# A change to a kernel

A Trainium2 kernel in Tile for eight cores. Each change is traced through the code before it is run; then its result is given, and at the end why.

## The inputs

From the reference program:

~~~python
kernel_name = 'mk_seq_postln_d1_jaxref_r8_eb6085'
_drawn_inputs = setup_float32
def setup_float32(seed: int=0):
    np.random.seed(seed)
    _w = jnp.asarray
    def _L0_attn_setup():
        import jax, jax.numpy as jnp
        import numpy as np
        MAX_DIST = 8
        GUIDANCE_WEIGHT = 0.4
        EPS_MAG = 1e-06
        EPS_COS = 1e-08
        EPS_WSUM = 1e-08
        key = jax.random.key(0)
        k1, k2 = jax.random.split(key)
        embeddings = jax.random.normal(k1, (4, 256, 128), dtype=jnp.float32)
        guidance_trajectories = jax.random.normal(k2, (64, 128), dtype=jnp.float32)
        return {'embeddings': embeddings, 'guidance_trajectories': guidance_trajectories}
    _L0_attn_in = _L0_attn_setup()
    def _L0_ffn_setup():
        import jax, jax.numpy as jnp
        import numpy as np
        B, S, D, F, E = (4, 256, 128, 512, 8)
        LN_EPS = 1e-05
        key = jax.random.key(0)
        ks = jax.random.split(key, 6)
        sc = 0.02
        return {'x': jax.random.normal(ks[0], (B, S, D), dtype=jnp.float32), 'Wr': jax.random.normal(ks[1], (D, E), dtype=jnp.float32) * sc, 'br': jnp.zeros((E,), jnp.float32), 'ln_g': jnp.ones((D,), jnp.float32), 'ln_b': jnp.zeros((D,), jnp.float32), 'W1': jax.random.normal(ks[2], (E, D, F), dtype=jnp.float32) * sc, 'b1': jnp.zeros((E, F), jnp.float32), 'W2': jax.random.normal(ks[3], (E, F, D), dtype=jnp.float32) * sc, 'b2': jnp.zeros((E, D), jnp.float32)}
    _L0_ffn_in = _L0_ffn_setup()
    _d = {'L0_attn_embeddings': _L0_attn_in['embeddings'], 'L0_attn_guidance_trajectories': _L0_attn_in['guidance_trajectories'], 'L0_ffn_Wr': _L0_ffn_in['Wr'], 'L0_ffn_br': _L0_ffn_in['br'], 'L0_ffn_ln_g': _L0_ffn_in['ln_g'], 'L0_ffn_ln_b': _L0_ffn_in['ln_b'], 'L0_ffn_W1': _L0_ffn_in['W1'], 'L0_ffn_b1': _L0_ffn_in['b1'], 'L0_ffn_W2': _L0_ffn_in['W2'], 'L0_ffn_b2': _L0_ffn_in['b2']}
    _x0 = _d['L0_attn_embeddings']
    _d['L0_attn_embeddings'] = jax.random.normal(jax.random.fold_in(jax.random.key(0), 1), (16, 256, 128), dtype=_x0.dtype)
    del _x0
    return _d
def setup_float32(seed=0):
    import zlib
    import numpy as np
    out = dict(_drawn_inputs(seed))
    spreads = {'L0_ffn_br': (0.0, 0.376),
     'L0_ffn_ln_g': (1.0, 0.6),
     'L0_ffn_ln_b': (0.0, 0.8),
     'L0_ffn_b1': (0.0, 0.8),
     'L0_ffn_b2': (0.0, 0.463)}
    factors = {'L0_ffn_Wr': 2.717, 'L0_ffn_W1': 4.831, 'L0_ffn_W2': 3.854}
    for name, (base, spread) in spreads.items():
        noise = np.random.default_rng([zlib.crc32(name.encode()), seed]).standard_normal(out[name].shape)
        drawn = base * np.exp(spread * noise) if base else spread * noise
        out[name] = jnp.asarray(drawn.astype(out[name].dtype))
    for name, factor in factors.items():
        out[name] = (out[name] * factor).astype(out[name].dtype)
    return out
def setup_inputs():
    return {k: jnp.asarray(v).astype(jnp.bfloat16) for k, v in setup_float32(0).items()}
~~~

## The kernel

This version passes the check below.

~~~python
import numpy as np
import ml_dtypes
from concourse import mybir
import concourse.bass as bass
from concourse.libnrt import logical_to_physical_core_id, PhysicalAddress, get_dma_mask_from_physical
F32 = mybir.dt.float32
BF = mybir.dt.bfloat16
U32 = mybir.dt.uint32
ACT = mybir.ActivationFunctionType
ALU = mybir.AluOpType
AX = mybir.AxisListType
def input_shard_spec():
    return {"L0_attn_embeddings": (("core_a", "core_b", "hbm"), None, None)}
def _consts():
    bf = ml_dtypes.bfloat16
    at = np.zeros((256, 256), np.float32)
    rs = np.ones(256, np.float32)
    for s in range(1, 256):
        w = min(s, 8)
        rs[s] = 10.0 * (w - 1) if w > 1 else 10.0
        for k in range(w):
            at[s - w + k, s] = (w - 1) + 9 * k if w > 1 else 1.0
    a = at.reshape(128, 2, 128, 2).transpose(0, 1, 3, 2).reshape(128, 512).astype(bf)
    cf = (1e-8 * rs.reshape(128, 2)).astype(np.float32)
    cf = np.concatenate([cf, np.arange(128, dtype=np.float32)[:, None], np.zeros((128, 1), np.float32)], 1)
    return a, cf
MASK_ON_EVAC = (0, 1, 2)
ORDER = (0, 3, 4, 1, 5, 2, 6, 7)
UNITS = ((0, 0), (3, 0), (0, 1), (3, 1), (4, 0), (1, 0), (4, 1), (1, 1), (5, 0), (5, 1), (2, 0), (6, 0), (2, 1), (6, 1), (7, 0), (7, 1))
AHEAD = 3
def kernel(tc, ins, outs):
    nc = tc.nc
    x, g = ins["L0_attn_embeddings"], ins["L0_attn_guidance_trajectories"]
    out = outs[0]
    V, S, T, P = nc.vector, nc.scalar, nc.tensor, nc.gpsimd
    at_np, cf_np = _consts()
    at_d = nc.inline_tensor(at_np, name="at")
    cf_d = nc.inline_tensor(cf_np, name="cf")
    E = mybir.EngineType
    with (
        tc.sbuf_pool(name="k", bufs=1) as k,
        tc.sbuf_pool(name="w", bufs=2) as w,
        tc.sbuf_pool(name="hsp", bufs=6) as hsp,
        tc.sbuf_pool(name="xmp", bufs=8) as xmp,
        tc.psum_pool(name="pa", bufs=7) as pa,
        tc.psum_pool(name="py", bufs=1) as py,
    ):
        gsb = k.tile([64, 128], BF, name="gsb")
        nc.sync.dma_start(out=gsb[:], in_=g[:, :])
        xt = k.tile([128, 2, 2, 128], BF, name="xt")
        nc.sync.dma_start(out=xt[:], in_=x.rearrange("b (p j) d -> p b j d", j=2))
        warm = k.tile([128, 2], F32, name="warm")
        V.memset(warm[:], 0.0)
        S.activation(warm[:, 1:2], warm[:, 0:1], ACT.Exp)
        wr = k.tile([128, 8], BF, name="wr")
        nc.sync.dma_start(out=wr[:], in_=ins["L0_ffn_Wr"][:, :])
        atb = k.tile([128, 512], BF, name="atb")
        nc.sync.dma_start(out=atb[:], in_=at_d[:])
        lg = k.tile([128, 2], BF, name="lg")
        nc.sync.dma_start(out=lg[:, 0:1], in_=ins["L0_ffn_ln_g"].rearrange("(p o) -> p o", o=1))
        nc.sync.dma_start(out=lg[:, 1:2], in_=ins["L0_ffn_ln_b"].rearrange("(p o) -> p o", o=1))
        w1 = k.tile([128, 8, 512], BF, name="w1")
        w2 = k.tile([128, 8, 4, 128], BF, name="w2")
        b1 = k.tile([1, 8, 512], BF, name="b1")
        for q in range(2):
            nc.sync.dma_start(out=w1[:, 4 * q:4 * q + 4, :], in_=ins["L0_ffn_W1"][4 * q:4 * q + 4].rearrange("e d f -> d e f"))
            if q == 0:
                nc.sync.dma_start(out=b1[:], in_=ins["L0_ffn_b1"].rearrange("(o e) f -> o e f", o=1))
        cf = k.tile([128, 4], F32, name="cf_sb")
        nc.sync.dma_start(out=cf[:], in_=cf_d[:])
        brb = k.tile([128, 8], BF, name="brb")
        nc.sync.dma_start(out=brb[:], in_=ins["L0_ffn_br"].rearrange("(o e) -> o e", o=1).broadcast_to([128, 8]))
        b2 = k.tile([8, 128], BF, name="b2")
        nc.sync.dma_start(out=b2[:], in_=ins["L0_ffn_b2"][:, :])
        for q in range(2):
            nc.sync.dma_start(out=w2[:, 4 * q:4 * q + 4], in_=ins["L0_ffn_W2"][4 * q:4 * q + 4].rearrange("e (p c) d -> p e c d", c=4))
        at = atb[:].rearrange("p (a j q) -> p a j q", a=2, j=2)
        epsr, iotap = cf[:, 0:2], cf[:, 2:3]
        ones = k.tile([128, 128], BF, name="ones")
        ident_t = k.tile([128, 128], BF, name="ident")
        shift_t = k.tile([128, 128], BF, name="shift")
        nident_t = k.tile([128, 128], BF, name="nident")
        ident, shift, nident = ident_t[:], shift_t[:], nident_t[:]
        mh = k.tile([128, 8], F32, name="mh")
        xTs = k.tile([128, 2, 2, 132], BF, name="xTs")
        xn = k.tile([128, 2, 2, 128], BF, name="xn")
        every = k.tile([128, 2, 8, 256], BF, name="every")
        junk = k.tile([128, 1024], F32, name="junk")
        gss = k.tile([64, 2], F32, name="gss")
        gn = k.tile([64, 128], BF, name="gn")
        gw = k.tile([128, 2, 72], BF, name="gw")
        gT = k.tile([128, 64], BF, name="gT")
        g4 = k.tile([64, 137], BF, name="g4")
        cw = k.tile([128, 8], F32, name="cw")
        xws = k.tile([128, 2, 2, 8], F32, name="xws")
        brf = k.tile([128, 8], F32, name="brf")
        mm = k.tile([128, 128], BF, name="mm")
        lgf = k.tile([128, 2], F32, name="lgf")
        wp = k.tile([128, 8, 512], BF, name="wp")
        yb = py.tile([128, 4, 128], F32, name="yb")
        D = [dict() for _ in range(2)]
        def warmup(n):
            wm = pa.tile([128, 512], F32, name="wm", tag="A")
            for _ in range(n):
                T.matmul(wm[:, 0:128], lhsT=ones[:], rhs=ones[:], start=True, stop=True, skip_group_check=True)
        def setup():
            V.memset(ones[:], 1.0)
            P.affine_select(ident, ones[:], pattern=[[-1, 128]], compare_op=ALU.is_equal, fill=0.0, base=0, channel_multiplier=1)
            V.tensor_scalar(nident, ident, -1.0, None, ALU.mult)
            P.affine_select(shift, ones[:], pattern=[[-1, 128]], compare_op=ALU.is_equal, fill=0.0, base=-1, channel_multiplier=1)
            P.memset(mh[:], -0.5)
            V.memset(xTs[:, :, 0, 128:132], 0.0)
            V.memset(xn[:, :, :, 0], 1.0)
            V.memset(g4[:, 128:129], 0.0)
        def gss_():
            V.scalar_tensor_tensor(junk[0:64, 0:128], gsb[:], 1.0, gsb[:], ALU.mult, ALU.mult, accum_out=gss[:, 0:1])
            V.tensor_scalar(gss[:, 0:1], gss[:, 0:1], 1e-16, None, ALU.max)
            P.tensor_tensor(gss[:, 1:2], gss[:, 0:1], mh[0:64, 0:1], ALU.pow)
        def front(h):
            d = D[h]
            d["pd"] = pd = pa.tile([128, 512], F32, name="pd", tag="A")
            d["dif"] = dif = pd[:, 0:256].rearrange("p (j d) -> p j d", j=2)
            T.matmul(dif, lhsT=nident, rhs=xt[:, h], start=True, stop=False, skip_group_check=True)
            for j in range(2):
                T.matmul(dif[:, j], lhsT=(shift if j else ident), rhs=xt[:, h, 1 - j, :], start=False, stop=True, skip_group_check=True)
            pt = pa.tile([128, 1024], BF, name="pt", tag="A")
            for j in range(2):
                T.transpose(pt[:, 128 * j:128 * j + 128], xt[:, h, j, :], ident)
            d["ss"] = ss = w.tile([128, 2], F32, name="ss")
            S.activation(junk[:, 256 * h:256 * h + 128], dif[:, 0], ACT.Square, accum_out=ss[:, 0:1])
            S.activation(junk[:, 256 * h + 128:256 * h + 256], dif[:, 1], ACT.Square, accum_out=ss[:, 1:2])
            V.tensor_copy(xTs[:, h, :, 0:128], pt[:, 0:256].rearrange("p (j q) -> p j q", j=2))
            sc = w.tile([128, 2], F32, name="sc")
            V.tensor_scalar(sc[:], ss[:], 1e-19, None, ALU.max)
            d["iv"] = iv = w.tile([128, 2], F32, name="iv")
            P.tensor_tensor(iv[:], sc[:], mh[:, 0:2], ALU.pow)
        def gprep():
            V.tensor_scalar(gn[:], gsb[:], gss[:, 1:2], 2.0, ALU.mult, ALU.mult)
            ptg = pa.tile([128, 1024], BF, name="ptg", tag="A")
            T.transpose(ptg[:, 0:64], gn[:], ident[0:64, 0:64])
            T.transpose(ptg[:, 64:128], gsb[:], ident[0:64, 0:64])
            V.tensor_copy(gw[:, 0, 0:64], ptg[:, 0:64])
            S.mul(gw[:, 1, 0:64], ptg[:, 0:64], -1.0)
            S.copy(gT[:], ptg[:, 64:128])
            V.tensor_copy(gw[:, 0, 64:72], wr[:])
            V.tensor_scalar(gw[:, 1, 64:72], wr[:], -1.0, None, ALU.mult)
        def gprep3():
            psg = pa.tile([128, 512], F32, name="psg", tag="A")
            T.matmul(psg[0:64, 0:8], lhsT=gT[:], rhs=wr[:], start=True, stop=True, skip_group_check=True)
            T.matmul(psg[:, 16:24], lhsT=ones[:], rhs=wr[:], start=True, stop=True, skip_group_check=True)
            for b in range(2):
                for j in range(2):
                    T.matmul(psg[:, 32 + 16 * b + 8 * j:40 + 16 * b + 8 * j], lhsT=xTs[:, b, j, 0:128], rhs=wr[:], start=True, stop=True, skip_group_check=True)
            V.tensor_scalar(g4[:, 0:128], gsb[:], 0.4, None, ALU.mult)
            V.tensor_scalar(g4[:, 129:137], psg[0:64, 0:8], 0.4, None, ALU.mult)
            V.tensor_scalar(cw[:], psg[:, 16:24], -1.0, None, ALU.mult)
            S.copy(xws[:].rearrange("p b j e -> p (b j e)"), psg[:, 32:64])
        def mprep():
            P.tensor_copy(lgf[:], lg[:])
            P.tensor_scalar(mm[:], ident, lgf[:, 0:1], None, ALU.mult)
            P.tensor_scalar(mm[0:1, :], ones[0:1, :], lgf[0:1, 0:1], -1.0, ALU.mult, ALU.mult)
            P.tensor_copy(mm[:, 0:1], lg[:, 1:2])
            P.tensor_copy(brf[:], brb[:])
        def wprep(i):
            e = ORDER[i]
            pw = pa.tile([128, 512], F32, name="pw", tag="A")
            T.matmul(pw[:], lhsT=mm[:], rhs=w1[:, e, :], start=True, stop=False)
            T.matmul(pw[:], lhsT=ident[0:1, :], rhs=b1[:, e, :], start=False, stop=True)
            if i % 2:
                S.copy(wp[:, e, :], pw[:])
            else:
                V.tensor_copy(wp[:, e, :], pw[:])
        def attn(h):
            d = D[h]
            dif, pd, ss, iv = d["dif"], d["pd"], d["ss"], d["iv"]
            dots = pd[:, 256:400].rearrange("p (j c) -> p j c", j=2)
            for j in range(2):
                hi = xTs[:, h, 1, 0:128] if j == 0 else xTs[:, h, 0, 1:129]
                T.matmul(dots[:, j], lhsT=hi, rhs=gw[:, 0, :], start=True, stop=False, skip_group_check=True)
                T.matmul(dots[:, j], lhsT=xTs[:, h, j, 0:128], rhs=gw[:, 1, :], start=False, stop=True, skip_group_check=True)
            inv = w.tile([128, 2], F32, name="inv")
            V.scalar_tensor_tensor(inv[:], ss[:], 1e-12, iv[:], ALU.is_gt, ALU.mult)
            mag = w.tile([128, 2], F32, name="mag")
            V.tensor_tensor(mag[:], ss[:], iv[:], ALU.mult)
            nm = w.tile([128, 2], F32, name="nm")
            V.tensor_reduce(nm[:], dots[:, :, 0:64], AX.X, ALU.max, negate=True)
            bi = w.tile([128, 2], F32, name="bi")
            V.tensor_tensor(bi[:], nm[:], inv[:], ALU.mult)
            c = w.tile([128, 2], F32, name="c")
            S.activation(c[:], mag[:], ACT.Tanh, scale=2.0)
            ex = w.tile([128, 2, 64], F32, name="ex")
            den = w.tile([128, 2], F32, name="den")
            for j in range(2):
                S.activation(ex[:, j], dots[:, j, 0:64], ACT.Exp, bias=bi[:, j:j + 1], scale=inv[:, j:j + 1], accum_out=den[:, j:j + 1])
            cs = w.tile([128, 2], F32, name="cs")
            V.scalar_tensor_tensor(cs[:], c[:], 0.6, inv[:], ALU.mult, ALU.mult)
            cn = w.tile([128, 2, 137], BF, name="cn")
            V.tensor_scalar(cn[:, 0, 0:128], dif[:, 0], cs[:, 0:1], None, ALU.mult)
            S.activation(cn[:, 1, 0:128], dif[:, 1], ACT.Copy, scale=cs[:, 1:2])
            P.tensor_copy(cn[:, :, 128], c[:])
            V.tensor_tensor(cn[:, :, 129:137], dots[:, :, 64:72], cs[:].rearrange("p (j o) -> p j o", o=1).broadcast_to([128, 2, 8]), ALU.mult)
            rd = w.tile([128, 2], F32, name="rd")
            V.reciprocal(rd[:], den[:])
            Q = w.tile([128, 2, 64], BF, name="Q")
            for j in range(2):
                V.tensor_scalar(Q[:, j], ex[:, j], rd[:, j:j + 1], c[:, j:j + 1], ALU.mult, ALU.mult)
            yield
            pn = pa.tile([128, 512], F32, name="pn", tag="A")
            num = pn[:, 0:274].rearrange("p (j c) -> p j c", j=2)
            paq = pa.tile([128, 512], F32, name="paq", tag="A")
            first = True
            for j in range(2):
                for a in range(2):
                    T.matmul(num[:, j], lhsT=at[:, a, j], rhs=cn[:, a], start=first, stop=False, skip_group_check=True)
                    first = False
            for a in range(2):
                T.matmul(paq[0:64, 0:256], lhsT=Q[:, a], rhs=at[:, a].rearrange("p j q -> p (j q)"), start=(a == 0), stop=(a == 1))
            aq = w.tile([64, 2, 128], BF, name="aq")
            S.copy(aq[:], paq[0:64, 0:256].rearrange("p (j q) -> p j q", j=2))
            yield
            for j in range(2):
                T.matmul(num[:, j], lhsT=aq[:, j], rhs=g4[:], start=False, stop=True, skip_group_check=True)
            rw = w.tile([128, 2], F32, name="rw")
            V.tensor_tensor(rw[:], num[:, :, 128], epsr, ALU.max)
            V.reciprocal(rw[:], rw[:])
            z = w.tile([128, 2, 128], F32, name="z")
            zw = w.tile([128, 2, 8], F32, name="zw")
            st = w.tile([128, 2, 6], F32, name="st")
            mv = w.tile([128, 2, 2], F32, name="mv")
            for j in range(2):
                V.scalar_tensor_tensor(z[:, j], num[:, j, 0:128], rw[:, j:j + 1], xt[:, h, j, :], ALU.mult, ALU.add)
            for j in range(2):
                V.bn_stats(st[:, j], z[:, j])
            for j in range(2):
                V.bn_aggr(mv[:, j], st[:, j])
            vv = w.tile([128, 2, 2], F32, name="vv")
            V.tensor_scalar(vv[:, 0], mv[:, :, 1], 1e-5, None, ALU.add)
            V.tensor_scalar(vv[:, 1], mv[:, :, 1], 1.0 + 1e-5, 1e-10, ALU.mult, ALU.add)
            rr = w.tile([128, 2, 2], F32, name="rr")
            P.tensor_tensor(rr[:, 0], vv[:, 0], mh[:, 0:2], ALU.pow)
            P.tensor_tensor(rr[:, 1], vv[:, 1], mh[:, 0:2], ALU.pow)
            d["x1"] = x1 = w.tile([128, 2, 128], F32, name="x1")
            for j in range(2):
                P.tensor_scalar(x1[:, j], z[:, j], mv[:, j, 0:1], rr[:, 0, j:j + 1], ALU.subtract, ALU.mult)
            for j in range(2):
                V.scalar_tensor_tensor(zw[:, j], num[:, j, 129:137], rw[:, j:j + 1], xws[:, h, j], ALU.mult, ALU.add)
            for j in range(2):
                V.scalar_tensor_tensor(zw[:, j], cw[:], mv[:, j, 0:1], zw[:, j], ALU.mult, ALU.add)
            lo = w.tile([128, 2, 8], F32, name="lo")
            for j in range(2):
                V.scalar_tensor_tensor(lo[:, j], zw[:, j], rr[:, 0, j:j + 1], brf[:], ALU.mult, ALU.add)
            m8 = w.tile([128, 2, 8], F32, name="m8")
            x8 = w.tile([128, 2, 8], U32, name="x8")
            for j in range(2):
                V.max(m8[:, j], lo[:, j])
            for j in range(2):
                V.max_index(x8[:, j], m8[:, j], lo[:, j])
            xi = w.tile([128, 2], BF, name="xi")
            V.tensor_copy(xi[:], x8[:, :, 0])
            nb = w.tile([128, 1], F32, name="nb")
            V.scalar_tensor_tensor(nb[:], mv[:, 0, 0:1], -1.0, rr[:, 1, 0:1], ALU.mult, ALU.mult)
            S.activation(xn[:, h, 0, 1:128], z[:, 0, 1:128], ACT.Identity, scale=rr[:, 1, 0:1], bias=nb[:])
            V.tensor_scalar(xn[:, h, 1, 1:128], z[:, 1, 1:128], mv[:, 1, 0:1], rr[:, 1, 1:2], ALU.subtract, ALU.mult)
            yield
            pmi = pa.tile([128, 512], F32, name="pmi", tag="A")
            for j in range(2):
                T.matmul(pmi[:, 128 * j:128 * j + 128], lhsT=xi[:, j:j + 1].broadcast_to([128, 128]), rhs=ident, start=True, stop=True, skip_group_check=True)
            pxn = pa.tile([128, 1024], BF, name="pxn", tag="A")
            for j in range(2):
                T.transpose(pxn[:, 128 * j:128 * j + 128], xn[:, h, j], ident)
            d["xnT"] = xnT = w.tile([128, 256], BF, name="xnT")
            S.copy(xnT[:], pxn[:, 0:256])
            d["mis"] = mis = w.tile([128, 256], BF, name="mis")
            S.copy(mis[:], pmi[:, 0:256])
            d["msk"] = msk = {}
            for e in ORDER:
                m = xmp.tile([128, 256], BF, name="m")
                msk[e] = m
                if e == ORDER[0]:
                    V.tensor_scalar(m[:], pmi[:, 0:256], float(e), None, ALU.is_equal)
                elif e == ORDER[1]:
                    V.scalar_tensor_tensor(m[:], mis[:], float(e), xnT[:], ALU.is_equal, ALU.mult)
                else:
                    V.tensor_scalar(m[:], mis[:], float(e), None, ALU.is_equal)
                    if e not in MASK_ON_EVAC:
                        P.tensor_tensor(m[:], m[:], xnT[:], ALU.mult)
                if e == ORDER[2]:
                    d["ohT"] = ohT = w.tile([8, 256], BF, name="ohT")
                    V.tensor_scalar(ohT[:], mis[0:8, :], iotap[0:8], None, ALU.is_equal)
            ngm = w.tile([128, 2], F32, name="ngm")
            V.tensor_scalar(ngm[:], m8[:, :, 0], -1.0, None, ALU.mult)
            el = w.tile([128, 2, 8], F32, name="el")
            gd = w.tile([128, 2], F32, name="gd")
            for j in range(2):
                S.activation(el[:, j], lo[:, j], ACT.Exp, bias=ngm[:, j:j + 1], accum_out=gd[:, j:j + 1])
            d["gate"] = gate = w.tile([128, 2], F32, name="gate")
            V.reciprocal(gate[:], gd[:])
            yield
        def ffn(h):
            d = D[h]
            xnT, msk, ohT = d["xnT"], d["msk"], d["ohT"]
            y = yb[:, 2 * h:2 * h + 2]
            hs = {}
            def second(i):
                e, u = UNITS[i]
                last = i == len(UNITS) - 1
                for j in range(2):
                    for c2 in range(2):
                        T.matmul(y[:, j], lhsT=hs[i][:, c2, 128 * j:128 * j + 128], rhs=w2[:, e, 2 * u + c2, :], start=False, stop=(last and c2 == 1), skip_group_check=True)
            for i, (e, u) in enumerate(UNITS):
                m = msk[e]
                ev = e in MASK_ON_EVAC
                src = xnT if ev else m
                hp = pa.tile([128, 2, 256], F32, name="hp", tag="A")
                for c2 in range(2):
                    T.matmul(hp[:, c2], lhsT=wp[:, e, 2 * u + c2::4], rhs=src[:], start=True, stop=True, skip_group_check=True)
                hs[i] = hsp.tile([128, 2, 256], BF, name="hs")
                if ev:
                    V.scalar_tensor_tensor(hs[i][:], hp[:], 0.0, m[:].rearrange("p (o t) -> p o t", o=1).broadcast_to([128, 2, 256]), ALU.max, ALU.mult)
                else:
                    S.activation(hs[i][:], hp[:], ACT.Relu)
                if i == AHEAD - 1:
                    for j in range(2):
                        T.matmul(y[:, j], lhsT=ohT[:, 128 * j:128 * j + 128], rhs=b2[:], start=(h == 0 and j == 0), stop=False, skip_group_check=True)
                if i >= AHEAD:
                    second(i - AHEAD)
                yield
            for i in range(len(UNITS) - AHEAD, len(UNITS)):
                second(i)
        def tail(h):
            d = D[h]
            y = yb[:, 2 * h:2 * h + 2]
            x2 = w.tile([128, 2, 128], F32, name="x2")
            st2 = w.tile([128, 2, 6], F32, name="st2")
            mv2 = w.tile([128, 2, 2], F32, name="mv2")
            for j in range(2):
                V.scalar_tensor_tensor(x2[:, j], y[:, j], d["gate"][:, j:j + 1], d["x1"][:, j], ALU.mult, ALU.add)
            for j in range(2):
                V.bn_stats(st2[:, j], x2[:, j])
            for j in range(2):
                V.bn_aggr(mv2[:, j], st2[:, j])
            v3 = w.tile([128, 2], F32, name="v3")
            V.tensor_scalar(v3[:], mv2[:, :, 1], 1e-5, None, ALU.add)
            r3 = w.tile([128, 2], F32, name="r3")
            P.tensor_tensor(r3[:], v3[:], mh[:, 0:2], ALU.pow)
            nb3 = w.tile([128, 2], F32, name="nb3")
            V.scalar_tensor_tensor(nb3[:], mv2[:, :, 0], -1.0, r3[:], ALU.mult, ALU.mult)
            V.tensor_scalar(every[:, h, 0, 0:128], x2[:, 0], mv2[:, 0, 0:1], r3[:, 0:1], ALU.subtract, ALU.mult)
            S.activation(every[:, h, 0, 128:256], x2[:, 1], ACT.Identity, scale=r3[:, 1:2], bias=nb3[:, 1:2])
        ov = out.rearrange("(r b) (p j) d -> p b r (j d)", r=8, j=2)
        def send(h):
            with tc.collective(replica_groups=[list(range(8))], shared_outs=[every[:, h]], sems=1, alternate_barrier_sems=bool(h)) as cc:
                recv = cc.sems[0]
                for arm in tc.SwitchCoreId([mybir.EngineType.Pool], n=128):
                    lgc = arm.logical
                    r = lgc % 8
                    tgt = logical_to_physical_core_id(lgc - r, 0, trn_type="TRN2")
                    pa_ = PhysicalAddress.from_phys(tgt)
                    if r:
                        mask = get_dma_mask_from_physical(arm.pa.phys, tgt)
                        cc.remote_dma(every[:, h, r, :], every[:, h, 0, :], remote_sem=recv, pid=pa_.pnc, routing_id=pa_.rid, dma_engine_mask=mask)
                    else:
                        cc.wait_entry_barrier(synchronizes=[every[:, h]])
                        cc.wait_inc(recv, 16 * 3 + 8 * 4, acquire=[every[:, h]])
            nc.sync.dma_start(out=ov[:, h], in_=every[:, h])
        with tc.manual_schedule(engines={E.PE, E.Pool}):
            setup()
            warmup(16)
            gss_()
            front(0)
            gprep()
            front(1)
            mprep()
            P.memset(every[:, :, 1:, :], 0.0)
            a0, a1 = attn(0), attn(1)
            next(a0)
            gprep3()
            next(a1)
            for i in range(3):
                wprep(i)
            next(a0)
            wprep(3)
            next(a1)
            wprep(4)
            next(a0)
            wprep(5)
            wprep(6)
            next(a1)
            wprep(7)
            next(a0)
            f0 = ffn(0)
            for _ in range(5):
                next(f0)
            next(a1)
            for _ in f0:
                pass
            tail(0)
            for _ in ffn(1):
                pass
        send(0)
        tail(1)
        send(1)
~~~

## The check

Each version is built for the chip and then run in the instruction-level simulator with its race detector on. The run must end, and the outputs must be finite and agree with the reference within bounds. A version can fail by a data race, a semaphore race, a deadlock, NaN or inf, wrong values, a read of memory that it has not written, or a refusal by the build. The simulator fills memory that was never written with NaN and refuses most reads of bytes that still belong to an earlier tile. Tile gives a tile its slot at its first write; tiles of one tag take their slots in the order in which the code first writes them, while other ready work may be reordered; a deadlock over slots is found when the kernel is built.

## Change 1, to the kernel above

~~~diff
--- before.py
+++ after.py
@@ -10,7 +10,8 @@
 ALU = mybir.AluOpType
 AX = mybir.AxisListType
 def input_shard_spec():
-    return {"L0_attn_embeddings": (("core_a", "core_b", "hbm"), None, None)}
+    ax = ("core_a", "core_b", "hbm")
+    return {"L0_attn_embeddings": (ax, None, None), "L0_ffn_W1": (ax, None, None), "L0_ffn_b1": (ax, None)}
 def _consts():
     bf = ml_dtypes.bfloat16
     at = np.zeros((256, 256), np.float32)
@@ -41,7 +42,7 @@
         tc.sbuf_pool(name="k", bufs=1) as k,
         tc.sbuf_pool(name="w", bufs=2) as w,
         tc.sbuf_pool(name="hsp", bufs=6) as hsp,
-        tc.sbuf_pool(name="xmp", bufs=8) as xmp,
+        tc.sbuf_pool(name="xmp", bufs=16) as xmp,
         tc.psum_pool(name="pa", bufs=7) as pa,
         tc.psum_pool(name="py", bufs=1) as py,
     ):
@@ -50,28 +51,24 @@
         xt = k.tile([128, 2, 2, 128], BF, name="xt")
         nc.sync.dma_start(out=xt[:], in_=x.rearrange("b (p j) d -> p b j d", j=2))
         warm = k.tile([128, 2], F32, name="warm")
-        V.memset(warm[:], 0.0)
-        S.activation(warm[:, 1:2], warm[:, 0:1], ACT.Exp)
         wr = k.tile([128, 8], BF, name="wr")
         nc.sync.dma_start(out=wr[:], in_=ins["L0_ffn_Wr"][:, :])
-        atb = k.tile([128, 512], BF, name="atb")
-        nc.sync.dma_start(out=atb[:], in_=at_d[:])
         lg = k.tile([128, 2], BF, name="lg")
         nc.sync.dma_start(out=lg[:, 0:1], in_=ins["L0_ffn_ln_g"].rearrange("(p o) -> p o", o=1))
         nc.sync.dma_start(out=lg[:, 1:2], in_=ins["L0_ffn_ln_b"].rearrange("(p o) -> p o", o=1))
-        w1 = k.tile([128, 8, 512], BF, name="w1")
-        w2 = k.tile([128, 8, 4, 128], BF, name="w2")
-        b1 = k.tile([1, 8, 512], BF, name="b1")
-        for q in range(2):
-            nc.sync.dma_start(out=w1[:, 4 * q:4 * q + 4, :], in_=ins["L0_ffn_W1"][4 * q:4 * q + 4].rearrange("e d f -> d e f"))
-            if q == 0:
-                nc.sync.dma_start(out=b1[:], in_=ins["L0_ffn_b1"].rearrange("(o e) f -> o e f", o=1))
+        w1 = k.tile([128, 512], BF, name="w1")
+        nc.sync.dma_start(out=w1[:], in_=ins["L0_ffn_W1"].rearrange("o d f -> d (o f)"))
+        b1 = k.tile([1, 512], BF, name="b1")
+        nc.sync.dma_start(out=b1[:], in_=ins["L0_ffn_b1"][:, :])
+        atb = k.tile([128, 512], BF, name="atb")
+        nc.sync.dma_start(out=atb[:], in_=at_d[:])
         cf = k.tile([128, 4], F32, name="cf_sb")
         nc.sync.dma_start(out=cf[:], in_=cf_d[:])
         brb = k.tile([128, 8], BF, name="brb")
         nc.sync.dma_start(out=brb[:], in_=ins["L0_ffn_br"].rearrange("(o e) -> o e", o=1).broadcast_to([128, 8]))
         b2 = k.tile([8, 128], BF, name="b2")
         nc.sync.dma_start(out=b2[:], in_=ins["L0_ffn_b2"][:, :])
+        w2 = k.tile([128, 8, 4, 128], BF, name="w2")
         for q in range(2):
             nc.sync.dma_start(out=w2[:, 4 * q:4 * q + 4], in_=ins["L0_ffn_W2"][4 * q:4 * q + 4].rearrange("e (p c) d -> p e c d", c=4))
         at = atb[:].rearrange("p (a j q) -> p a j q", a=2, j=2)
@@ -97,6 +94,8 @@
         mm = k.tile([128, 128], BF, name="mm")
         lgf = k.tile([128, 2], F32, name="lgf")
         wp = k.tile([128, 8, 512], BF, name="wp")
+        wmine = k.tile([128, 512], BF, name="wmine")
+        nrow = k.tile([1, 128], BF, name="nrow")
         yb = py.tile([128, 4, 128], F32, name="yb")
         D = [dict() for _ in range(2)]
         def warmup(n):
@@ -105,45 +104,58 @@
                 T.matmul(wm[:, 0:128], lhsT=ones[:], rhs=ones[:], start=True, stop=True, skip_group_check=True)
         def setup():
             V.memset(ones[:], 1.0)
+            V.memset(warm[:], 0.0)
+            S.activation(warm[:, 1:2], warm[:, 0:1], ACT.Exp)
             P.affine_select(ident, ones[:], pattern=[[-1, 128]], compare_op=ALU.is_equal, fill=0.0, base=0, channel_multiplier=1)
-            V.tensor_scalar(nident, ident, -1.0, None, ALU.mult)
             P.affine_select(shift, ones[:], pattern=[[-1, 128]], compare_op=ALU.is_equal, fill=0.0, base=-1, channel_multiplier=1)
             P.memset(mh[:], -0.5)
+            P.memset(every[:, 1, 1:6, :], 0.0)
+            V.tensor_scalar(nident, ident, -1.0, None, ALU.mult)
             V.memset(xTs[:, :, 0, 128:132], 0.0)
             V.memset(xn[:, :, :, 0], 1.0)
             V.memset(g4[:, 128:129], 0.0)
+            V.memset(nrow[:], -1.0)
+            V.memset(every[:, 0, 1:6, :], 0.0)
         def gss_():
             V.scalar_tensor_tensor(junk[0:64, 0:128], gsb[:], 1.0, gsb[:], ALU.mult, ALU.mult, accum_out=gss[:, 0:1])
             V.tensor_scalar(gss[:, 0:1], gss[:, 0:1], 1e-16, None, ALU.max)
             P.tensor_tensor(gss[:, 1:2], gss[:, 0:1], mh[0:64, 0:1], ALU.pow)
-        def front(h):
+            V.tensor_copy(gw[:, 0, 64:72], wr[:])
+            V.tensor_scalar(gw[:, 1, 64:72], wr[:], -1.0, None, ALU.mult)
+            V.tensor_scalar(g4[:, 0:128], gsb[:], 0.4, None, ALU.mult)
+        def front_pe(h):
             d = D[h]
             d["pd"] = pd = pa.tile([128, 512], F32, name="pd", tag="A")
             d["dif"] = dif = pd[:, 0:256].rearrange("p (j d) -> p j d", j=2)
             T.matmul(dif, lhsT=nident, rhs=xt[:, h], start=True, stop=False, skip_group_check=True)
             for j in range(2):
                 T.matmul(dif[:, j], lhsT=(shift if j else ident), rhs=xt[:, h, 1 - j, :], start=False, stop=True, skip_group_check=True)
-            pt = pa.tile([128, 1024], BF, name="pt", tag="A")
+            d["pt"] = pt = pa.tile([128, 1024], BF, name="pt", tag="A")
             for j in range(2):
                 T.transpose(pt[:, 128 * j:128 * j + 128], xt[:, h, j, :], ident)
+        def front_ss(h):
+            d = D[h]
+            dif = d["dif"]
             d["ss"] = ss = w.tile([128, 2], F32, name="ss")
             S.activation(junk[:, 256 * h:256 * h + 128], dif[:, 0], ACT.Square, accum_out=ss[:, 0:1])
             S.activation(junk[:, 256 * h + 128:256 * h + 256], dif[:, 1], ACT.Square, accum_out=ss[:, 1:2])
-            V.tensor_copy(xTs[:, h, :, 0:128], pt[:, 0:256].rearrange("p (j q) -> p j q", j=2))
+            V.tensor_copy(xTs[:, h, :, 0:128], d["pt"][:, 0:256].rearrange("p (j q) -> p j q", j=2))
+        def front_iv(h):
+            d = D[h]
             sc = w.tile([128, 2], F32, name="sc")
-            V.tensor_scalar(sc[:], ss[:], 1e-19, None, ALU.max)
+            V.tensor_scalar(sc[:], d["ss"][:], 1e-19, None, ALU.max)
             d["iv"] = iv = w.tile([128, 2], F32, name="iv")
             P.tensor_tensor(iv[:], sc[:], mh[:, 0:2], ALU.pow)
-        def gprep():
+        def gprep_a():
             V.tensor_scalar(gn[:], gsb[:], gss[:, 1:2], 2.0, ALU.mult, ALU.mult)
-            ptg = pa.tile([128, 1024], BF, name="ptg", tag="A")
+            D[0]["ptg"] = ptg = pa.tile([128, 1024], BF, name="ptg", tag="A")
             T.transpose(ptg[:, 0:64], gn[:], ident[0:64, 0:64])
             T.transpose(ptg[:, 64:128], gsb[:], ident[0:64, 0:64])
+        def gprep_b():
+            ptg = D[0]["ptg"]
             V.tensor_copy(gw[:, 0, 0:64], ptg[:, 0:64])
             S.mul(gw[:, 1, 0:64], ptg[:, 0:64], -1.0)
             S.copy(gT[:], ptg[:, 64:128])
-            V.tensor_copy(gw[:, 0, 64:72], wr[:])
-            V.tensor_scalar(gw[:, 1, 64:72], wr[:], -1.0, None, ALU.mult)
         def gprep3():
             psg = pa.tile([128, 512], F32, name="psg", tag="A")
             T.matmul(psg[0:64, 0:8], lhsT=gT[:], rhs=wr[:], start=True, stop=True, skip_group_check=True)
@@ -151,25 +163,25 @@
             for b in range(2):
                 for j in range(2):
                     T.matmul(psg[:, 32 + 16 * b + 8 * j:40 + 16 * b + 8 * j], lhsT=xTs[:, b, j, 0:128], rhs=wr[:], start=True, stop=True, skip_group_check=True)
-            V.tensor_scalar(g4[:, 0:128], gsb[:], 0.4, None, ALU.mult)
             V.tensor_scalar(g4[:, 129:137], psg[0:64, 0:8], 0.4, None, ALU.mult)
             V.tensor_scalar(cw[:], psg[:, 16:24], -1.0, None, ALU.mult)
             S.copy(xws[:].rearrange("p b j e -> p (b j e)"), psg[:, 32:64])
         def mprep():
-            P.tensor_copy(lgf[:], lg[:])
-            P.tensor_scalar(mm[:], ident, lgf[:, 0:1], None, ALU.mult)
-            P.tensor_scalar(mm[0:1, :], ones[0:1, :], lgf[0:1, 0:1], -1.0, ALU.mult, ALU.mult)
-            P.tensor_copy(mm[:, 0:1], lg[:, 1:2])
-            P.tensor_copy(brf[:], brb[:])
-        def wprep(i):
-            e = ORDER[i]
-            pw = pa.tile([128, 512], F32, name="pw", tag="A")
-            T.matmul(pw[:], lhsT=mm[:], rhs=w1[:, e, :], start=True, stop=False)
-            T.matmul(pw[:], lhsT=ident[0:1, :], rhs=b1[:, e, :], start=False, stop=True)
-            if i % 2:
-                S.copy(wp[:, e, :], pw[:])
-            else:
-                V.tensor_copy(wp[:, e, :], pw[:])
+            S.copy(lgf[:], lg[:])
+            S.mul(mm[:], ident, lgf[:, 0:1])
+            S.mul(mm[0:1, :], nrow[:], lgf[0:1, 0:1])
+            S.copy(mm[:, 0:1], lg[:, 1:2])
+        def wprep_pe():
+            D[0]["pw"] = pw = pa.tile([128, 512], F32, name="pw", tag="A")
+            T.matmul(pw[:], lhsT=mm[:], rhs=w1[:], start=True, stop=False)
+            T.matmul(pw[:], lhsT=ident[0:1, :], rhs=b1[:], start=False, stop=True)
+        def wprep_evac():
+            S.copy(wmine[:], D[0]["pw"][:])
+        def gather():
+            with tc.collective(replica_groups=[list(range(8))], shared_outs=[wp[:]], sems=1) as cc:
+                (recv,) = cc.sems
+                cc.remote_dma_broadcast_einops(wp[:], wmine[:], remote_sem=recv, repeat="R p f -> S p R f")
+                cc.wait_inc(recv, 16, acquire=[wp[:]])
         def attn(h):
             d = D[h]
             dif, pd, ss, iv = d["dif"], d["pd"], d["ss"], d["iv"]
@@ -192,6 +204,7 @@
             den = w.tile([128, 2], F32, name="den")
             for j in range(2):
                 S.activation(ex[:, j], dots[:, j, 0:64], ACT.Exp, bias=bi[:, j:j + 1], scale=inv[:, j:j + 1], accum_out=den[:, j:j + 1])
+            yield
             cs = w.tile([128, 2], F32, name="cs")
             V.scalar_tensor_tensor(cs[:], c[:], 0.6, inv[:], ALU.mult, ALU.mult)
             cn = w.tile([128, 2, 137], BF, name="cn")
@@ -199,6 +212,7 @@
             S.activation(cn[:, 1, 0:128], dif[:, 1], ACT.Copy, scale=cs[:, 1:2])
             P.tensor_copy(cn[:, :, 128], c[:])
             V.tensor_tensor(cn[:, :, 129:137], dots[:, :, 64:72], cs[:].rearrange("p (j o) -> p j o", o=1).broadcast_to([128, 2, 8]), ALU.mult)
+            yield
             rd = w.tile([128, 2], F32, name="rd")
             V.reciprocal(rd[:], den[:])
             Q = w.tile([128, 2, 64], BF, name="Q")
@@ -239,13 +253,11 @@
             rr = w.tile([128, 2, 2], F32, name="rr")
             P.tensor_tensor(rr[:, 0], vv[:, 0], mh[:, 0:2], ALU.pow)
             P.tensor_tensor(rr[:, 1], vv[:, 1], mh[:, 0:2], ALU.pow)
-            d["x1"] = x1 = w.tile([128, 2, 128], F32, name="x1")
-            for j in range(2):
-                P.tensor_scalar(x1[:, j], z[:, j], mv[:, j, 0:1], rr[:, 0, j:j + 1], ALU.subtract, ALU.mult)
             for j in range(2):
                 V.scalar_tensor_tensor(zw[:, j], num[:, j, 129:137], rw[:, j:j + 1], xws[:, h, j], ALU.mult, ALU.add)
             for j in range(2):
                 V.scalar_tensor_tensor(zw[:, j], cw[:], mv[:, j, 0:1], zw[:, j], ALU.mult, ALU.add)
+            yield
             lo = w.tile([128, 2, 8], F32, name="lo")
             for j in range(2):
                 V.scalar_tensor_tensor(lo[:, j], zw[:, j], rr[:, 0, j:j + 1], brf[:], ALU.mult, ALU.add)
@@ -272,6 +284,9 @@
             S.copy(xnT[:], pxn[:, 0:256])
             d["mis"] = mis = w.tile([128, 256], BF, name="mis")
             S.copy(mis[:], pmi[:, 0:256])
+            d["x1"] = x1 = w.tile([128, 2, 128], F32, name="x1")
+            for j in range(2):
+                P.tensor_scalar(x1[:, j], z[:, j], mv[:, j, 0:1], rr[:, 0, j:j + 1], ALU.subtract, ALU.mult)
             d["msk"] = msk = {}
             for e in ORDER:
                 m = xmp.tile([128, 256], BF, name="m")
@@ -284,9 +299,11 @@
                     V.tensor_scalar(m[:], mis[:], float(e), None, ALU.is_equal)
                     if e not in MASK_ON_EVAC:
                         P.tensor_tensor(m[:], m[:], xnT[:], ALU.mult)
-                if e == ORDER[2]:
+                if e == ORDER[1]:
                     d["ohT"] = ohT = w.tile([8, 256], BF, name="ohT")
                     V.tensor_scalar(ohT[:], mis[0:8, :], iotap[0:8], None, ALU.is_equal)
+                if e == ORDER[1] or h == 1:
+                    yield
             ngm = w.tile([128, 2], F32, name="ngm")
             V.tensor_scalar(ngm[:], m8[:, :, 0], -1.0, None, ALU.mult)
             el = w.tile([128, 2, 8], F32, name="el")
@@ -349,7 +366,7 @@
             S.activation(every[:, h, 0, 128:256], x2[:, 1], ACT.Identity, scale=r3[:, 1:2], bias=nb3[:, 1:2])
         ov = out.rearrange("(r b) (p j) d -> p b r (j d)", r=8, j=2)
         def send(h):
-            with tc.collective(replica_groups=[list(range(8))], shared_outs=[every[:, h]], sems=1, alternate_barrier_sems=bool(h)) as cc:
+            with tc.collective(replica_groups=[list(range(8))], shared_outs=[every[:, h]], sems=1, alternate_barrier_sems=not h) as cc:
                 recv = cc.sems[0]
                 for arm in tc.SwitchCoreId([mybir.EngineType.Pool], n=128):
                     lgc = arm.logical
@@ -363,40 +380,60 @@
                         cc.wait_entry_barrier(synchronizes=[every[:, h]])
                         cc.wait_inc(recv, 16 * 3 + 8 * 4, acquire=[every[:, h]])
             nc.sync.dma_start(out=ov[:, h], in_=every[:, h])
-        with tc.manual_schedule(engines={E.PE, E.Pool}):
+        allc = {E.PE, E.Pool, E.DVE, E.Activation}
+        with tc.manual_schedule(engines=allc):
             setup()
-            warmup(16)
+            warmup(20)
             gss_()
-            front(0)
-            gprep()
-            front(1)
+            front_pe(0)
+            front_ss(0)
+            front_pe(1)
+            gprep_a()
+            front_iv(0)
+            front_ss(1)
+            gprep_b()
+            front_iv(1)
             mprep()
-            P.memset(every[:, :, 1:, :], 0.0)
             a0, a1 = attn(0), attn(1)
             next(a0)
+            next(a0)
+            wprep_pe()
+            next(a1)
+            wprep_evac()
             gprep3()
-            next(a1)
-            for i in range(3):
-                wprep(i)
-            next(a0)
-            wprep(3)
-            next(a1)
-            wprep(4)
-            next(a0)
-            wprep(5)
-            wprep(6)
-            next(a1)
-            wprep(7)
+            V.memset(every[:, :, 6:, :], 0.0)
+            next(a0)
+            P.tensor_copy(brf[:], brb[:])
+        gather()
+        with tc.manual_schedule(engines=allc):
+            next(a1)
+            next(a0)
+            next(a1)
+            next(a0)
+            next(a1)
+            next(a0)
+            next(a1)
             next(a0)
             f0 = ffn(0)
-            for _ in range(5):
-                next(f0)
-            next(a1)
+            next(f0)
+            next(f0)
+            next(a1)
+            for _ in a0:
+                pass
+            n = 0
             for _ in f0:
+                n += 1
+                if n >= 3:
+                    next(a1, None)
+            for _ in a1:
                 pass
+            f1 = ffn(1)
+            for _ in range(4):
+                next(f1)
             tail(0)
-            for _ in ffn(1):
+            for _ in f1:
                 pass
         send(0)
-        tail(1)
+        with tc.manual_schedule(engines=allc):
+            tail(1)
         send(1)
~~~

### Trace

1. Hunks in order.
- Shard spec: W1 and b1 are split over the cores.
- `xmp` goes from 8 to 16 slots.
- Loads: `w1` becomes [128,512] and `b1` [1,512]; `atb` and `w2` load later.
- New `wmine` and `nrow`.
- `setup` and `gss_` take moved memsets and copies.
- `front` becomes `front_pe`, `front_ss`, `front_iv`; `gprep` is split in two.
- `mprep` moves to ScalarE; `wprep` handles one expert.
- `gather` fills `wp` [128,8,512] by a collective with its own semaphore.
- `attn` gains yields; `x1` and `ohT` move.
- `send` flips the alternate flag.
- The main order changes, and four engines are now scheduled by hand.

2. Shapes of the shards. W1 is (8,128,512), so a core holds (1,128,512); `"o d f -> d (o f)"` with o = 1 gives [128,512], the shape of `w1[:]`. b1's shard is (1,512), the shape of `b1[:]`. In `wprep_pe` the matmuls are K=128 and K=1 with N=512 fp32, which is 2 KiB, one bank. Shapes agree.

3. Is `mm` the same matrix? `S.copy(lgf[:], lg[:])` makes fp32 scales, and `S.mul(mm[:], ident, lgf[:, 0:1])` scales each partition. Row 0 is then overwritten by `nrow` (-1.0) times `lgf[0:1,0:1]`, which is -g0 as before, and column 0 by `lg[:, 1:2]`. The three writes overlap on one engine, and Tile tracks the overlaps. `nrow` is memset in `setup`. The Trainium skill's ScalarE page says scale may be a per-partition [128,1] pointer operand, so the new operand is legal. `brf` is still written, by `P.tensor_copy(brf[:], brb[:])` before the gather; its first read is in the `lo` lines of `attn`, after it.

4. Does every reader find its producer under its name? `gw[:, :, 64:72]` and `g4[:, 0:128]` are filled in `gss_`, columns 0:64 in `gprep_b`, before the first `next(a0)`. `d["pt"]`, `d["ss"]`, `d["iv"]`, `D[0]["ptg"]` and `D[0]["pw"]` are each set before use. `cw`, `xws` and `g4[:, 129:137]` come from `gprep3`, traced before either generator reaches `num` with `g4`. `gprep3` reads `xTs` of both halves, written by `front_ss(0)` and `front_ss(1)`. No unwritten read appears.

5. Zeroing of `every`. The old memset covered r = 1..7 for both halves. The new ones cover half 1 r 1..5 (Pool), half 0 r 1..5 (DVE), and both halves r 6..7 (DVE). r = 0 comes from `tail`. The union is complete. All these writes are traced before both sends, whose `shared_outs=[every[:, h]]` and entry-barrier `synchronizes` name the same bytes, so the change of engine gives Tile a dependency to carry.

6. Yields run by hand. For a0: y1 after `den`, y2 after `cn`, y3 after `Q`, y4 after `aq`, y5 after `zw`, y6 after `xn`, y7 after the second mask, y8 at the end. Before the gather a0 reaches y3 and a1 y1. Afterwards the alternating calls take a1 to y2, a0 to y4, a1 to y3, a0 to y5, a1 to y4, a0 to y6, a1 to y5, a0 to y7.

7. Is `ohT` present when `ffn(0)` starts? The body looks it up at the first `next(f0)`; a0 is at y7, past `e == ORDER[1]`, where `ohT` is now created. `msk` then holds experts 0 and 3, and UNITS 0 and 1 use exactly 0 and 3. The dict is shared, and the rest of a0 fills it before unit 2, which needs expert 0 again, and unit 4, the first with expert 4. No KeyError.

8. Does a1 finish? It reaches y6 before `for _ in a0`. The loop over f0 gives units 2..15, 14 trips, and trips 3..14 call `next(a1, None)` 12 times. a1 has 8 mask yields and one final yield left, so it ends within them. `ffn(1)` then finds every mask, and `tail(1)` finds `gate`. Masks: 8 + 8 = 16 tiles for 16 slots, so no mask of half 1 waits on half 0. Growth is 8 x 512 bytes = 4 KiB per partition, while `w1` shrinks by 7 KiB and `b1` reserves 7 KiB less.

9. Could seven PSUM slots deadlock now that four engines keep code order? Tag A in order: wm, pd0, pt0, pd1, pt1, ptg, pw is seven. psg is eighth; by then wm, pt0, pt1, ptg have all accessors earlier in the code, and pd0 ended at a0's y2. pn0 and paq0 come with pd1 already finished at a1's y2. pn0 ends in the `zw` reads before y5; pn1 and paq1 follow. pmi0 and pxn0 are evacuated before y7. In ffn each hp is evacuated in its own trip, and pmi1, pxn1 in one resume of a1. Every slot wanted is released by instructions earlier in code order, so no cycle forms. `hs` has at most four live of six.

10. The `yb` bank. `tail(0)` now comes after four units of f1. Unit 2 writes b2 into half 1 with start False, and unit 3 runs `second(0)`. Only `h == 0 and j == 0` uses start, so nothing clears bits that half 1 needs: the first write to its columns overwrites and later ones add. DVE's reads of half 0 meet TensorE writes in the same bank; Tile serialises same-bank pairs of two engines. The Trainium skill's PSUM page allows a synchronised read in the middle of an accumulation. Half 0 is complete before f1 starts.

11. The gather. The pattern `"R p f -> S p R f"` lays source R at `wp[:, R, :]`, matching `wp[:, e, 2 * u + c2::4]` if rank equals expert. The shard axes are those of x, whose rank order the output map `(r b)` already uses. Is 16 the right count? The helper's engine split is not printed; 16 engines over 8 destinations would put 2 on each, and 8 sources times 2 make 16, consistent with the constant. The body of the helper, entry barrier included, is unseen. `wp` has no earlier local writer or reader, so an early arrival destroys nothing, and `acquire=[wp[:]]` orders the first PE read.

12. Can Pool block across cores? `wmine` depends on ScalarE, TensorE and earlier Pool work (`ident`), none behind the gather's wait, so each core can send. Barrier flags run False, True, False for gather, `send(0)`, `send(1)`: neighbours differ, which closes reuse between successive collectives. `send(0)` does not need `tail(1)`.

13. Weighing. No certain fault was met. The riskiest access is the remote write into `wp`, closed by `cc.wait_inc(recv, 16, acquire=[wp[:]])`, with the helper's count as the leftover doubt. The forecast is that the version passes.

Verdict before the run: it passes the check (chance of passing: 77 in 100).

### Result

The version passed the check.

## Why change 1 passed

A near version deadlocked:

~~~text
concourse.bass_interp.DeadlockException: Deadlock detected!
Tile m_600 (needed by I-601, InstTensorScalarPtr from kernel.py::299) is waiting for a slot of tag 'm' (without tag= or offset=, a tile's tag is its name) of pool 'xmp' (bufs=8); all of that tag's slots are held by m_464, m_518, m_529, m_542, m_554, m_565, m_577, m_588.
If the tiles on a line above must be live at the same time, raise bufs= for their tag or give some of them another tag.
Core 0, ins I-602, InstTensorTensor from kernel.py::301 deadlocked waiting for instruction I-601, InstTensorScalarPtr from kernel.py::299 to complete in instruction I-602
[cut]
~~~

From that version to this one:

~~~diff
--- before.py
+++ after.py
@@ -43,5 +43,5 @@
         tc.sbuf_pool(name="w", bufs=2) as w,
         tc.sbuf_pool(name="hsp", bufs=6) as hsp,
-        tc.sbuf_pool(name="xmp", bufs=8) as xmp,
+        tc.sbuf_pool(name="xmp", bufs=16) as xmp,
         tc.psum_pool(name="pa", bufs=7) as pa,
         tc.psum_pool(name="py", bufs=1) as py,
~~~

The likeliest break was the masks. Half 1's masks are now interleaved with `ffn(0)`, and DVE is in `allc`, so DVE issues in code order. The line that holds is `tc.sbuf_pool(name="xmp", bufs=16)`: 8 + 8 mask tiles each get a slot, so none waits for a release.

The near version differs only in `bufs=8`, and its message shows the cost. `m_600`, written by I-601 and multiplied in place by I-602 on Pool, is half 1's last mask, expert 7, traced after unit 11. Seven holders, `m_518` to `m_588`, are half 1's earlier masks. Counting tiles and instructions back from `m_518` makes `m_464` half 0's mask for expert 2 (likely; the message does not name it).

Expert 2 is in `MASK_ON_EVAC`, so its last reader is unit 12, `(2, 1)`: `V.scalar_tensor_tensor(hs[i][:], hp[:], 0.0, m[:]...)` on DVE. That stands behind I-601 on the same queue, so I-601 waits for an instruction that cannot pass it.

The deciding rule comes from code and message together: on one hand-ordered engine's queue, a tile's first write must not precede the last read of the tile whose slot it needs, when that read stands on the same queue. The earlier passing kernel had 8 slots, but its `manual_schedule` listed only PE and Pool, so DVE's evacuations could be placed first.

The trace in hindsight. Step 8 decided it: "8 + 8 = 16 tiles for 16 slots, so no mask of half 1 waits on half 0". Its counts hold: 14 trips, 12 calls, 9 yields left. It did not say which read would have closed a cycle with 8 slots. Step 1 is wrong on one harmless point: of `w2` only the tile line moved, and its two loads are still the last ones issued. 

Step 11's split of 16 engines over 8 destinations was a guess about an unprinted helper; the settled rule, 8 senders adding 2 each, gives the same 16. Step 12 took the gather's barrier flag as False from an unprinted default. The pass settles the simulator's side of both doubts, and the build's side of the PSUM slot order in step 9. Nothing was run on a chip.

To carry over. When an engine is newly put under a hand-written order and tiles of one tag are interleaved with their readers, check for each tile beyond `bufs` that the last read of the tile it replaces, if it is on that engine too, comes earlier on its queue.
